# A change to a kernel

A Trainium2 kernel in raw Bass. Each change is traced through the code before it is run; then its result is given, and at the end why.

## The inputs

From the reference program:

~~~python
kernel_name = 'mk_gnn_preln_d4_gnn_r64_111ab1'
~~~

The reference program's inputs, by name, type and shape:

~~~text
x: float32 [100000, 64]
src: int32 [50000]
dst: int32 [50000]
edge_type_16: int32 [50000]
L0_gnn_weight: float32 [16, 64, 64]
L1_gnn_Wl: float32 [3, 64, 64]
L1_gnn_Wr: float32 [3, 64, 64]
L1_gnn_b: float32 [3, 64]
L2_gnn_weight1: float32 [64, 64]
L2_gnn_weight2: float32 [64, 64]
L3_gnn_Wl1: float32 [128, 64]
L3_gnn_bl1: float32 [128]
L3_gnn_Wr1: float32 [128, 64]
L3_gnn_br1: float32 [128]
L3_gnn_att1: float32 [4, 32]
L3_gnn_bias1: float32 [128]
L3_gnn_Wl2: float32 [64, 128]
L3_gnn_bl2: float32 [64]
L3_gnn_Wr2: float32 [64, 128]
L3_gnn_br2: float32 [64]
L3_gnn_att2: float32 [1, 64]
L3_gnn_bias2: float32 [64]
~~~

## The kernel

This version passes the check below. Parts that the changes do not touch are left out, as marked.

~~~python
from contextlib import ExitStack
import numpy as np
import concourse.bass as bass
from concourse import mybir
ALU = mybir.AluOpType
ACT = mybir.ActivationFunctionType
F32 = mybir.dt.float32
F16 = mybir.dt.float16
BF16 = mybir.dt.bfloat16
I32 = mybir.dt.int32
AX_X = mybir.AxisListType.X
P = 128
N = 100000
E = 50000
D = 64
D2 = 2 * D
C = 28
CHUNKS = 14
TURNS = CHUNKS // 2
TILES = C * CHUNKS
ROWS = P * TILES
G4 = 4
GROUPS = C // G4
PC = 14
PCHUNKS = TILES // PC
NP_ = 125
NT = N // NP_
NC = 16
# ... lines 29 to 33 left out
HI = (N >> 8) + 1
# ... lines 35 to 58 left out
def build_program(nc, x, src, dst, etype, w0, wl, wr, wb, w1, w2, gwl1, gbl1, gwr1, gbr1, gatt1, gbias1,
                  gwl2, gbl2, gwr2, gbr2, gatt2, gbias2, out):
    with ExitStack() as ctx:
# ... lines 62 to 65 left out
        def rows(name, width=D):
            return dram(name, [P, TILES * width])
        def by_row(t, width=D):
# ... lines 69 to 87 left out
        first_seg, last_seg, first_tail = edges("first_seg"), edges("last_seg"), edges("first_tail")
        inv_in, rs_in, rs_src, rs_dst = edges("inv_in"), edges("rs_in"), edges("rs_src"), edges("rs_dst")
        etf = edges("etf")
        tmp = edges("tmp")
        srci, dsti = edges("srci", I32), edges("dsti", I32)
        srcq, dstq = edges("srcq", I32), edges("dstq", I32)
        EE = sb("EE", [P, 3 * HEADS, TILES])
# ... lines 95 to 97 left out
        HH = sb("HH", [P, 2, C * D2])
        R = sb("R", [P, 2, C * D2])
        O = sb("O", [P, 2, C * D2])
        PG = sb("PG", [P, 2, PC * D])
        AT = sb("AT", [P, 2, 512])
        SX = sb("SX", [P, 2, 1024])
        XC = sb("XC", [P, C * D])
        SQ = sb("SQ", [P, C * D])
# ... lines 106 to 110 left out
        iota_h = sb("iota_h", [P, HI + 1], F16)
        relc = sb("relc", [P, RELS // 2])
        ones = sb("ones", [3, P], BF16)
        zeroh = sb("zeroh", [P, 512], F16)
# ... lines 115 to 132 left out
        CARRY = sb("CARRY", [P, P])
# ... lines 134 to 138 left out
        PS = ctx.enter_context(nc.psum_tensor("PS", [P, 8, 512], F32))
# ... lines 140 to 149 left out
        s_xn = [sem(f"node_rows_loaded{j}") for j in range(7)]
        s_nvars, s_ndevs, s_nscales = sem("node_variances"), sem("node_deviations"), sem("node_scales")
        s_nh, s_nunit, s_nput, s_nadd = sem("node_h_halves"), sem("node_units_made"), sem("node_units_put"), sem("node_rows_added")
        s_nout = [sem(f"node_rows_stored{j}") for j in range(3)]
        s_rscaled = sem("second_operands_scaled")
        s_hot2, s_counted, s_deg = sem("source_one_hots_made"), sem("sources_counted"), sem("out_degree_step")
# ... lines 156 to 181 left out
        s_turned, s_copied = sem("groups_transposed"), sem("transposed_copied")
        s_mult, s_out = sem("groups_multiplied"), sem("products_copied")
        s_ready, s_done = sem("chunk_ready"), sem("chunk_done")
        s_carry = sem("carry_multiplied")
# ... lines 186 to 213 left out
        CD = C * D
        ALL = GROUPS * CHUNKS
        def edge_units(v):
            made = [("step0", v), ("back2", v - 3)], [("step1", v - 1), ("sum", v - 1), ("back1", v - 2)], [("step2", v - 2), ("back0", v - 1)]
# ... lines 218 to 220 left out
        EDGE_RING = 3
# ... lines 222 to 230 left out
        ident16, types16 = zeroh[:, 512 - P:], tmp[:].bitcast(F16)[:, 0:TILES]
# ... lines 232 to 235 left out
        for i in range(CHUNKS + 2):
            NORMS += [("table0", i - 2)] * (0 <= i - 2 < CHUNKS) + [("h", i + 1)] * (i + 1 < CHUNKS) + [("lone3", i - 1)] * (0 <= i - 1 < CHUNKS)
        NORM_AT = {norm: n for n, norm in enumerate(NORMS)}
# ... lines 239 to 245 stand in the diff
        spare = EE[:].rearrange("p k t -> p (k t)")
        homes = [t[:, NW:NW + NW4] for t in upper] + [spare[:, 4 * NW:4 * NW + NW4], flat[2][:, 400:400 + NW4], flat[2][:, 900:900 + NW4],
                                                      W0[:].rearrange("p j f -> p (j f)")[:, 0:NW4]]
# ... lines 249 to 261 stand in the diff
                         [flat[2][:, k * 512:k * 512 + NW4] for k in range(2)]],
                        [[flat[1][0:NP_, 5 * NW + (5 * b + k) * NC:5 * NW + (5 * b + k + 1) * NC] for k in range(5)] for b in range(2)])
        NSTATS = tmp[0:NP_, 0:6 * NC].rearrange("p (c k) -> p c k", k=6)
# ... lines 265 to 270 stand in the diff
        def early_units(t):
            return node_units(t - 2, 0, EARLY_GROUPS)
        RSTATS = flat[2][:, 0:6 * C].rearrange("p (c k) -> p c k", k=6)
        RLN = [flat[2][:, (6 + k) * C:(7 + k) * C] for k in range(6)]
        RNORMS = len(NORMS)
        by_feature = lambda t: t.rearrange("p (f t) -> p f t", t=C)
# ... lines 277 to 286 stand in the diff
        def slots_at(at):
            return range(-(-at * NSLOTS // (4 * CHUNKS)), -(-(at + 1) * NSLOTS // (4 * CHUNKS)))
        FEATS_AT_ONCE = 8
        INFO_LEFT = TILES - 56
        SP_KEEPS = range(2, 22)
        def kept_rows(turn):
            by_sp = turn in SP_KEEPS
            return (s_pst_sp if by_sp else s_pst)[turn % 2], 16 * sum((at in SP_KEEPS) == by_sp for at in range(turn % 2, turn + 1, 2))
        HOT_COLS = 7
        HOT_BATCHES = TILES // HOT_COLS // 4
        HOT_P = [SX[:].bitcast(F16)[:, b, 0:HOT_COLS * P].rearrange("p (j n) -> p j n", n=P) for b in range(2)]
        HOT_T = [XB[:].bitcast(F16)[:, b, 0:HOT_COLS * TILES].rearrange("p (j n) -> p j n", n=TILES) for b in range(2)]
        HOT_AT = [flat[3][:, b * 2 * HOT_COLS:(b + 1) * 2 * HOT_COLS].rearrange("p (f j) -> p f j", f=2) for b in range(2)]
        SRC_P, SRC_T = EE[:, 8, :], EE[:, 9, :]
        MASKED = [SX[:].rearrange("p b n -> p (b n)"), EE[:, 6:, :].rearrange("p k t -> p (k t)")[:, 0:2048]]
        LAST_PARTS = ((0, 3 * G4), (3 * G4, 2 * G4), (5 * G4, 2 * G4))
# ... lines 303 to 308 stand in the diff
                before[phase, name] = counts.get(name, 0)
                counts[name] = counts.get(name, 0) + n
        plan("prep", patch=16, carry=1, ln=1)
        LAYERS = [f"layer{k}" for k in range(4)]
        for k, layer in enumerate(LAYERS):
            normed = k >= 2
            plan(layer, ld=TURNS * 16, res=normed * TURNS * 16, st=(1 + normed) * TURNS * 16, tot=TURNS * 16, gath=TURNS * 16 * G4,
                 scan=CHUNKS, ready=GROUPS * CHUNKS + 1, group=GROUPS * CHUNKS + 1, done=(CHUNKS + len(LAST_PARTS)) * normed, ln=normed, carry=1,
# ... lines 317 to 328 left out
        SUM_LAG = 2
# ... lines 330 to 333 left out
        XL = [t.rearrange("p b n -> p (b n)") for t in (G[:], XB[:])]
# ... lines 335 to 337 left out
        def chunk(t, c, width):
            return t[:, bass.ds(c * width, width)]
        def over(ap, n):
            return ap.unsqueeze(2).broadcast_to([ap.shape[0], ap.shape[1], n])
        def cut(ap, n=D):
            return ap.rearrange("p (m n) -> p m n", n=n)
        def paired(eng, turns, body, start=0):
            with eng.Fori(start, turns) as it:
                for b in range(2):
                    body(2 * it + b, it, b)
# ... lines 348 to 358 left out
        def _(sp):
# ... lines 360 to 364 left out
            for to, of, loaded in ((dsti, dst, s_dst), (srci, src, s_in), (tmp[:].bitcast(I32), etype, s_in)):
                for first, end in ((0, EVEN), (EVEN, FULL)):
                    sp.dma_start(to[first:end, :], of[first * TILES:end * TILES].rearrange("(p t) -> p t", t=TILES)).then_inc(loaded, 16)
                sp.dma_start(to[FULL:P, 0:REST], of[FULL * TILES:E].rearrange("(p t) -> p t", p=1)).then_inc(loaded, 16)
# ... lines 369 to 386 left out
            def load_x(i):
# ... lines 388 to 390 left out
                sp.dma_start(XS[k], chunk(xsrc, i, CD)).then_inc(s_x[k], 16)
            def load_xd(i):
                for b in range(2):
                    sp.wait_ge(*kept_rows(PCHUNKS + 2 * i + b))
                sp.dma_start(XD, chunk(xdst, i, CD)).then_inc(s_xd, 16)
            def keep(name, to, i, of):
                sp.dma_start(chunk(to, i, CD), of).then_inc(s_kept[name][i % 2], 16)
# ... lines 398 to 401 left out
            for i in range(CHUNKS + 2):
# ... lines 403 to 424 left out
                if 0 <= chained < CHUNKS:
                    sp.wait_ge(s_added, chained + 1)
                    sp.dma_start(chunk(resid[0], chained, CD), XD).then_inc(s_kept_res, 16)
            for name in s_kept:
                for b in range(2):
                    sp.wait_ge(s_kept[name][b], 16 * TURNS)
# ... lines 431 to 433 left out
            sp.dma_start(states_l2[ROWS:ROWS + 1, :], XC[0:1, 0:D]).then_inc(s_lone, 16)
# ... lines 435 to 437 left out
            def products_out(phase):
                def wait(i, b):
                    sp.wait_ge(s_out, before[phase, "group"] + AHEAD + GROUPS * (i + 1))
# ... lines 441 to 443 left out
                    sp.wait_ge(s_done, before[phase, "done"] + 1 + i)
                return wait
            def patched(phase, n):
# ... lines 447 to 453 stand in the diff
            def early_nodes(t):
# ... lines 455 to 462 stand in the diff
                def right_in(i, b):
                    sp.dma_start(cut(HH[:, b, :], D2)[:, :, D:], cut(chunk(table[k], i, CD))).then_inc(s_ld[b], 16)
                def residual_in(i, b):
                    sp.dma_start(XB[:, b, :], chunk(resid[k - 2], i, CD)).then_inc(s_res[b], 16)
                def states_out(i, b):
                    sp.dma_start(chunk(table[k + 1], i, CD), O[:, b, 0:CD]).then_inc(s_st[b], 16)
                    if normed:
                        sp.dma_start(chunk(resid[k - 1], i, CD), XB[:, b, :]).then_inc(s_st[b], 16)
                def stored(b, turns):
                    sp.wait_ge(s_st[b], before[layer, "st"] + 16 * kept * turns)
                def body(i, b, last_it, first=False, more=True):
                    sp.wait_ge(s_scan, before[layer, "scan"] + 1 + i)
                    sp.dma_start(chunk(total[k + 1], i, CD), R[:, b, 0:CD]).then_inc(s_tot[b], 16)
                    if normed and not first:
                        sp.wait_ge(s_done, before[layer, "done"] + i)
                        states_out(i - 1, 1 - b)
                    if more:
                        sp.wait_ge(s_copied, before[layer, "group"] + GROUPS * (i + 1))
                        right_in(i + 2, b)
                    if not normed:
                        sp.wait_ge(s_out, before[layer, "group"] + AHEAD + GROUPS * (i + 1))
                        states_out(i, b)
                    elif not first and not (isinstance(i, int) and i == CHUNKS - 1):
                        stored(1 - b, last_it + 1)
                        residual_in(i + 1, 1 - b)
                for b in range(2):
# ... lines 489 to 513 stand in the diff
                    sp.wait_ge(s_tot[b], before[layer, "tot"] + 16 * (TURNS + 1))
                    stored(b, TURNS)
                if k == 3:
                    for j in range(3):
                        sp.wait_ge(s_nout[j], 16 * len(range(j, EARLY, 3)))
# ... lines 519 to 522 left out
            def att1_states(i, b):
                sp.dma_start(XB[:, b, :], chunk(table[4], i * (-1) + (CHUNKS - 1), CD)).then_inc(s_ld[b], 16)
            def att1_turn(i, it, b, more=True):
# ... lines 526 to 529 left out
                sp.dma_start(chunk(xl1, i * (-1) + (CHUNKS - 1), 2 * CD), O[:, b, :]).then_inc(s_st[b], 16)
# ... lines 531 to 533 left out
            for b in range(2):
                att1_turn(CHUNKS - 2 + b, None, b, more=False)
                sp.wait_ge(s_st[b], before["att1", "st"] + 16 * TURNS)
            barrier()
            def load_sums(i, b):
                sp.dma_start(XL[b], chunk(xl1, i, 2 * CD)).then_inc(s_ld[b], 16)
# ... lines 540 to 542 left out
            def sums(i, it, b, more=True):
# ... lines 544 to 546 left out
                sp.dma_start(chunk(total_g1, i, 2 * CD), R[:, b, :]).then_inc(s_st[b], 16)
                products_out("sum1")(i, b)
                sp.dma_start(chunk(table_l2, i, CD), O[:, b, 0:CD]).then_inc(s_rows[b], 16)
                sp.dma_start(chunk(table_r2, i, CD), O[:, b, CD:]).then_inc(s_rows[b], 16)
            paired(sp, TURNS - 1, sums)
            for b in range(2):
                sums(CHUNKS - 2 + b, TURNS - 1, b, more=False)
                sp.wait_ge(s_rows[b], 32 * (TURNS + 1))
                sp.wait_ge(s_st[b], before["sum1", "st"] + 16 * TURNS)
# ... lines 556 to 563 left out
            def dst_rows(i, b):
                sp.dma_start(XB[:, b, :], chunk(table_r2, CHUNKS - 1 - i, CD)).then_inc(s_ld[b], 16)
# ... lines 566 to 569 left out
            for i in range(CHUNKS):
# ... lines 571 to 574 left out
                sp.dma_start(chunk(xl2, CHUNKS - 1 - i, CD), NEAR[i % 4]).then_inc(s_kept_near[i % 4], 16)
# ... lines 576 to 603 left out
        def _(pool):
# ... lines 605 to 675 left out
            def keep_rows(turn):
                b, to = turn % 2, (xsrc, xdst)[turn // PCHUNKS]
# ... lines 678 to 719 left out
            for k, layer in enumerate(LAYERS):
                normed = k >= 2
# ... lines 722 to 775 left out
        def _(dve):
# ... lines 777 to 779 left out
            def col(k):
                return cols[:, k:k + 1]
# ... lines 782 to 991 left out
            def by_parts(out_, in0, in1, op, size=G4):
                n = out_.shape[1]
                for at in range(0, n, size):
                    some = slice(at, min(at + size, n))
                    last = tt(out_[:, some], in0[:, some], in1[:, some], op)
                return last
# ... lines 998 to 1042 left out
            def beside(i, g):
                now, chained, summed = i + 1, i - 1, i - 2
                if g == 0 and 0 <= summed < CHUNKS:
                    dve.wait_ge(s_added, summed + 1)
                    stats("table0", summed, XD)
                if g == 1:
                    if 0 <= summed < CHUNKS:
                        scale("table0", summed)
                    if now < CHUNKS:
                        dve.wait_ge(s_x[now % 3], 16 * (now // 3 + 1))
                        stats("h", now, XS[now % 3])
                if g == 2 and now < CHUNKS:
                    scale("h", now)
                if not 0 <= chained < CHUNKS:
                    return
                if 2 <= g <= 4:
                    sum_messages(chained, (range(0, 24), range(24, 48), range(48, D))[g - 2])
                if g == 4:
                    add_chain(chained)
                if g == 5:
                    dve.wait_ge(s_chain, chained + 1)
                    stats("lone3", chained, O[:, chained % 2, 0:CD])
                if g == 6:
                    scale("lone3", chained)
                    add_x_of_dst(chained)
# ... lines 1068 to 1165 left out
            def new_states(k, layer, part, i, b, first, n):
                some, rows_ = slice(first, first + n), slice(first * D, (first + n) * D)
# ... lines 1168 to 1170 left out
                dve.wait_ge(s_out, before[layer, "group"] + AHEAD + GROUPS * i + (first + n) // G4)
# ... lines 1172 to 1185 left out
                dve.scalar_tensor_tensor(out=shift, in0=total_, scalar=-0.5, in1=inv, op0=ALU.mult, op1=ALU.mult).then_inc(s_scales, 1)
            def new_first(layer):
                o, xb = FIRST_OUT, FIRST_RESID
# ... lines 1189 to 1196 stand in the diff
                    last = dve.bn_stats(NSTATS[:, j, :], rows_[:, j * D:(j + 1) * D])
                step(last)
                tt(total_n, NSTATS[:, :, 1], NSTATS[:, :, 4], ALU.add)
                tt(spread_n, NSTATS[:, :, 2], NSTATS[:, :, 5], ALU.add)
                step(tt(NDIFF, NSTATS[:, :, 1], NSTATS[:, :, 4], ALU.subtract))
                step(dve.scalar_tensor_tensor(out=NDIFF, in0=NDIFF, scalar=D / 4.0, in1=NDIFF, op0=ALU.mult, op1=ALU.mult))
                tt(spread_n, spread_n, NDIFF, ALU.add).then_inc(s_nvars, 1)
            def node_scale(k):
                total_n, _, dev_n, inv_n, shift_n = nodes(k).norms[k % 2]
                dve.wait_ge(s_ndevs, k + 1)
                if k >= 2:
                    dve.wait_ge(s_nh, 2 * k - 2)
                step(dve.reciprocal(inv_n, dev_n))
                dve.scalar_tensor_tensor(out=shift_n, in0=total_n, scalar=-0.5, in1=inv_n, op0=ALU.mult, op1=ALU.mult).then_inc(s_nscales, 1)
# ... lines 1211 to 1217 stand in the diff
                if g == 2 and t % 2 == 1 and t // 2 < EARLY:
                    node_scale(t // 2)
                if g == 4 and t % 2 == 0 and 0 <= t // 2 - 4 < EARLY:
                    node_add(t // 2 - 4)
            for b in range(2):
                dve.sem_inc(s_tot[b], 16)
            for k, layer in enumerate(LAYERS):
                normed = k >= 2
                def rows_of(i, it, b, between=None):
# ... lines 1227 to 1229 left out
                    for g in range(GROUPS):
# ... lines 1231 to 1246 left out
                            else:
                                dve.wait_ge(s_ld[b], before[layer, "ld"] + 16 * (it + 1))
                            step(dve.memset(col(SCR), 0.0))
# ... lines 1250 to 1257 stand in the diff
                def source_hots(i):
                    for h in range(2):
                        step(cast(HOT_AT[h], EE[:, 8:10, bass.ds(i * (2 * HOT_COLS) + (k * 2 * HOT_BATCHES + h) * HOT_COLS, HOT_COLS)]))
                        dve.wait_ge(s_counted, i * 2 + (k * 2 * HOT_BATCHES + h + 1))
                        for j in range(HOT_COLS):
                            ts(HOT_P[h][:, j, :], iota_h[:, 0:P], HOT_AT[h][:, 0, j:j + 1], None, ALU.is_equal)
                            last = ts(HOT_T[h][:, j, :], iota_h[:, 0:TILES], HOT_AT[h][:, 1, j:j + 1], None, ALU.is_equal)
                        last.then_inc(s_hot2, 1)
                if k == 2:
                    dve.wait_ge(s_counted, 4 * HOT_BATCHES + AHEAD + 1)
                    ts(SRC_P, PS[:, 0, 0:TILES], 1.0, None, ALU.max).then_inc(s_deg, 1)
# ... lines 1269 to 1280 stand in the diff
                    def turn(i, it, b, last_it):
                        rows_of(i, it, b, lambda: finish(i - 1, last_it, 1 - b))
                    for i in range(1, CHUNKS):
                        turn(i, i // 2, i % 2, (i - 1) // 2)
                    step.reset()
                    patch()
                    dve.wait_ge(s_res[1], before[layer, "res"] + 16 * TURNS)
                    dve.wait_ge(s_done, before[layer, "done"] + CHUNKS - 1)
                    for part, (first, n) in enumerate(LAST_PARTS):
                        new_states(k, layer, CHUNKS - 1 + part, CHUNKS - 1, 1, first, n)
                else:
                    def turn(i, it, b):
# ... lines 1293 to 1299 stand in the diff
                if normed:
                    dve.wait_ge(s_out, before[layer, "group"] + AHEAD + GROUPS * CHUNKS + 1)
                    new_first(layer)
# ... lines 1303 to 1393 left out
            def weights(i, k):
# ... lines 1395 to 1397 left out
                if k == 0:
                    made = ts(z, z, 1e-16, None, ALU.add)
                elif k == 1:
                    made = dve.reciprocal(z, z)
                else:
                    made = tt(some, some, z, ALU.mult)
                made.then_inc(s_rscaled, 1)
            def weigh(n, half):
                i, g = divmod(n, GROUPS)
                b, first = i % 2, g * G4 + half * (G4 // 2)
# ... lines 1408 to 1410 left out
                rows_ = head_rows(XL[b][:, first * D2:(first + G4 // 2) * D2])
# ... lines 1412 to 1435 left out
            for n in range(ALL + SUM_LAG):
                i, g = divmod(n, GROUPS)
                for q in range(G4):
# ... lines 1439 to 1444 left out
                    if q >= 2 and n >= SUM_LAG:
                        made = elu(n - SUM_LAG, slice((q - 2) * 256, (q - 1) * 256))
# ... lines 1447 to 1509 left out
            def weighted2(i, it, b, first=False):
# ... lines 1511 to 1516 left out
                for g in range(GROUPS):
                    rows_, at = slice(g * G4 * D, (g + 1) * G4 * D), bass.ds(i * C + g * G4, G4)
# ... lines 1519 to 1536 left out
        def _(pe):
# ... lines 1538 to 1603 left out
            def edge_unit(stage, u):
                n = UNIT_AT[stage, u]
                bank, k = 5 + n % EDGE_RING, u % 2
# ... lines 1607 to 1643 left out
            pe.matmul(PS[:, 5, 0:D], CARRY[:], LAST[1], start=True, stop=True).then_inc(s_ecarry, 1)
# ... lines 1645 to 1647 left out
            pe.matmul(PS[:, 3, D:3 * D], cols[:, MISS:MISS + 1].broadcast_to([P, P]), WG2[:], start=True, stop=True).then_inc(s_carry, 1)
            barrier()
            def turn(phase, i, b, g, n=G4, freed=None):
                if phase in LAYERS or phase == "sum1":
                    pe.wait_ge(s_ready, before[phase, "ready"] + GROUPS * i + g + 1)
                else:
                    pe.wait_ge(s_ready, before[phase, "ready"] + 1 + i)
                if phase == "att1":
                    pe.wait_ge(s_left, GROUPS * i + g + 1)
                if 2 <= g < GROUPS:
                    pe.wait_ge(*(freed(i, g - 2) if freed else (s_copied, before[phase, "group"] + GROUPS * i + g - 1)))
                k = (g + b * GROUPS) % 2
                for q in range(n):
                    last = pe.transpose(PS[:, 4 + k, q * P:(q + 1) * P], HH[:, b, (g * G4 + q) * D2:(g * G4 + q + 1) * D2], ident[:])
                last.then_inc(s_turned, 1)
            def multiply(phase, i, b, g, weights, bias, width, n=G4, to_bank=None, ready=None):
                k = (g + b * GROUPS) % 2
                at = before[phase, "group"] + GROUPS * i + g
                if ready is None:
                    pe.wait_ge(s_copied, before[phase, "group"] + GROUPS * i + g + 1)
# ... lines 1668 to 1679 left out
            def products(phase, *how, beside=None):
                def body(i, it, b):
                    for g in range(GROUPS + 2):
                        if g < GROUPS:
                            turn(phase, i, b, g)
                        if g >= 2:
                            multiply(phase, i, b, g - 2, *how)
# ... lines 1687 to 1706 stand in the diff
                    for q in range(4):
                        last = pe.transpose(PS[0:NP_, bank, q * P:(q + 1) * P], home.lone[2][k][:, q * NP_:(q + 1) * NP_], ident[:])
                else:
                    which = int(stage[4])
                    pe.wait_ge(s_nput, NODE_AT["turn" if which == 0 else f"step{which - 1}", w] + 1)
                    last = pe.matmul(PS[:, bank, 0:4 * NP_], WS[:, which, :], home.turned[k] if which == 0 else home.lone[which - 1][k],
                                     start=True, stop=True, skip_group_check=True)
                last.then_inc(s_nunit, 1)
# ... lines 1715 to 1728 stand in the diff
                        pe.wait_ge(s_hot2, i * 2 + (k * 2 * HOT_BATCHES + h + 1))
# ... lines 1730 to 1747 stand in the diff
            def sums1(i, b, g):
                k = (g + b * GROUPS) % 2
                at = before["att1", "group"] + GROUPS * i + g
                pe.wait_ge(s_copied, at + 1)
                pe.wait_ge(s_out, at + 1)
                pe.matmul(PS[:, k, :], WG1[:, 0:D2], AT[:, k, :], start=True, stop=True, skip_group_check=True)
                for q in range(G4):
                    last = pe.matmul(PS[:, 6 + k, q * P:(q + 1) * P], AT[:, k, q * P:(q + 1) * P], WG1[:, D2:], start=True, stop=True,
                                     skip_group_check=True)
                last.then_inc(s_mult, 1)
            def scored1(i, b, g):
                k = (g + b * GROUPS) % 2
                pe.wait_ge(s_leaky, GROUPS * i + g + 1)
                for q in range(G4):
                    at = (g * G4 + q) * HEADS
                    last = pe.matmul(PS[:, 2 + b, at:at + HEADS], SX[:, k, q * P:(q + 1) * P], ATTD[:], start=True, stop=True,
                                     skip_group_check=True)
# ... lines 1765 to 1775 left out
            def softmax(heads, at, spread=False):
# ... lines 1777 to 1787 left out
                pe.matmul(PS[:, 2, 0:heads], CARRY[:], tz[:, 4, 0:heads], start=True, stop=True).then_inc(s_sm, 1)
# ... lines 1789 to 1799 left out
            def multiply1(n, width=G4):
                k = n % 2
                pe.wait_ge(s_elu, n + 1 + AHEAD)
                pe.wait_ge(s_out, before["sum1", "group"] + n + 1)
                for q in range(width):
                    pe.matmul(PS[:, 6 + k, q * D2:(q + 1) * D2], ELU[n % 4][:, q * P:(q + 1) * P], WG2[:], start=q == 0, stop=False,
                              skip_group_check=True)
                pe.matmul(cut(PS[:, 6 + k, 0:width * D2], D2)[:, :, D:], ones[:], PARTS[:, 3].unsqueeze(1).broadcast_to([3, width, D]), start=False,
                          stop=True, skip_group_check=True).then_inc(s_mult, 1)
# ... lines 1809 to 1816 left out
            pe.matmul(PS[:, 3, 0:D2], CARRY[:], R[:, 1, (C - 1) * D2:], start=True, stop=True).then_inc(s_carry, 1)
# ... lines 1818 to 1821 left out
            for v in range(NROUNDS):
                for unit in node_units(v):
                    node_unit(*unit)
            barrier()
# ... lines 1826 to 1832 stand in the diff
            barrier = Barrier(act)
            act.wait_ge(s_fill, 6)
            loads = [(W0[r * D:(r + 1) * D], w0.rearrange("(j r) k o -> r k j o", r=2)[r]) for r in range(2)]
# ... lines 1836 to 1838 left out
            loads += [(SQ[:, 0:D], gwl1), (SQ[:, D:D2], gwr1), (SQ[0:D, D2:2 * D2], gwl2), (SQ[D:P, D2:2 * D2], gwr2)]
# ... lines 1840 to 1848 left out
            for to, of in loads:
                act.dma_start(to, of).then_inc(s_w, 16)
# ... lines 1851 to 1855 left out
            with act.Fori(0, HTURNS) as it:
                for b in range(2):
# ... lines 1858 to 1867 left out
                    act.activation(one_, one_, ACT.Relu, bias=onec[:], scale=-1.0).then_inc(s_hot_low, 1)
            barrier()
            def square(n, ln, parts=P):
                act.wait_ge(s_xc, ln)
                act.activation(SQ[0:parts, 0:n * D], XC[0:parts, 0:n * D], ACT.Square).then_inc(s_sq, 1)
# ... lines 1873 to 1879 left out
            def turned(u):
# ... lines 1881 to 1884 left out
                act.copy(AT[:, u % 2, :], PS[:, u % 2, :]).then_inc(s_at, 1)
            def message_out(u):
                act.wait_ge(s_mhalf, 2 * u + 2)
                if u >= 2:
                    act.wait_ge(s_unit, UNIT_AT["sum", u - 2] + 1)
                act.copy(MSG[u % 2], PS[:, 4, 0:256]).then_inc(s_mcopy, 1)
            def put(stage, u):
# ... lines 1892 to 1899 left out
                to = {"sum": R[:, b, 0:CD], "back0": HH[:, b, 0:CD], "back1": HH[:, b, CD:], "back2": O[:, b, 0:CD]}[stage]
# ... lines 1901 to 1919 left out
            def beside(i, g):
                now, chained, summed = i + 1, i - 1, i - 2
                if g == 0 and 0 <= summed < CHUNKS:
                    normal("lone3", summed, 1, O[:, summed % 2, 0:CD], O[:, summed % 2, 0:CD], s_lnorm3)
                if g in (1, 2) and 0 <= summed < CHUNKS:
                    normal("table0", summed, g - 1, XD, R[:, summed % 2, CD:], s_norm0)
                if g in (3, 4) and now < CHUNKS:
                    h_half(now, g - 3)
                if g == 6 and 0 <= chained < CHUNKS:
                    normal("lone3", chained, 0, O[:, chained % 2, 0:CD], O[:, chained % 2, 0:CD], s_lnorm3)
# ... lines 1930 to 1959 left out
            def copy(phase, i, b, g, n=G4):
# ... lines 1961 to 1964 left out
                act.copy(AT[:, k, 0:n * P], PS[:, 4 + k, 0:n * P]).then_inc(s_copied, 1)
            def multiplied(phase, i, g):
                act.wait_ge(s_mult, before[phase, "group"] + GROUPS * i + g + 1 + AHEAD)
            def out_rows(func, free=None):
                def put(phase, i, b, g, n=G4, free=free):
# ... lines 1970 to 1975 left out
            def products(phase, first, put, beside=None):
                def body(i, it, b):
                    for g in range(GROUPS + 2):
                        if g < GROUPS:
                            first(phase, i, b, g)
                        if g >= 2:
                            put(phase, i, b, g - 2)
                        if beside:
                            beside(i, g)
                return body
            def node_put(stage, w):
                n, k = NODE_AT[stage, w], w % 2
                bank, half, home = node_bank(n), (w % 2) * NW // 2, nodes(w // 2)
# ... lines 1989 to 2000 left out
            def node_root(k):
                act.wait_ge(s_nvars, k + 1)
                act.activation(nodes(k).norms[k % 2][2], nodes(k).norms[k % 2][1], ACT.Sqrt, bias=epsc[0:NP_, :], scale=1.0 / D).then_inc(s_ndevs, 1)
            def node_half(k, half, parts=range(2)):
                act.wait_ge(s_nscales, k + 1)
# ... lines 2006 to 2012 stand in the diff
            def early_nodes(t, g):
                units = early_units(t)
                if g < len(units):
                    node_put(*units[g])
                if g == 4 and t % 2 == 0 and t // 2 < EARLY:
                    node_root(t // 2)
                if g in (5, 6) and 1 <= t <= EARLY_GROUPS:
                    node_half((t - 1) // 2, (t - 1) % 2, [g - 5])
            for k, layer in enumerate(LAYERS):
                normed = k >= 2
                def free(i, b):
                    act.wait_ge(s_st[b], before[layer, "st"] + ((i - b) * (8 * (1 + normed)) if not isinstance(i, int) else
# ... lines 2025 to 2036 left out
                def deviations(count, first, n):
                    act.wait_ge(s_vars, normed_at + count)
                    act.activation(RLN[2][:, first:first + n], RLN[1][:, first:first + n], ACT.Sqrt, bias=epsc[:], scale=1.0 / D).then_inc(s_devs, 1)
# ... lines 2040 to 2053 left out
                def first_row():
                    copy(layer, CHUNKS, 0, 0, 1)
                    multiplied(layer, CHUNKS, 0)
                    act.activation(FIRST_OUT, PS[:, 6, 0:D], ACT.Relu if k < 2 else ACT.Identity).then_inc(s_out, 1)
                def normed_last():
                    for part, (first, n) in enumerate(LAST_PARTS):
                        deviations(CHUNKS + part, first, n)
                        act.wait_ge(s_scales, normed_at + CHUNKS + part)
                        normal_rows(1, first, n).then_inc(s_done, 1)
                put = out_rows(ACT.Relu if k < 2 else ACT.Identity, free)
                if k == 2:
                    act.wait_ge(s_deg, 1)
                    act.activation(rs_dst[:], SRC_P, ACT.Sqrt).then_inc(s_deg, 1)
                if k == 3:
                    scaled(0, range(GROUPS))
                    for i in range(CHUNKS):
                        def beside(i, g):
                            if i + 1 < CHUNKS and g < GROUPS:
# ... lines 2072 to 2078 stand in the diff
                elif k == 2:
                    for i in range(CHUNKS):
# ... lines 2081 to 2092 stand in the diff
                barrier()
            def score_sums(phase, i, b, g):
                k = (g + b * GROUPS) % 2
                multiplied(phase, i, g)
                if isinstance(g, int) and g >= 2:
                    act.wait_ge(s_scored, GROUPS * i + g - 1)
                act.activation(SX[:, k, 0:512], PS[:, k, :], ACT.Identity, bias=blc[:, 0:1]).then_inc(s_sums, 1)
            def scores1(i, it, b):
                def left(g):
                    act.wait_ge(s_g[b][g], before["att1", "gath"] + 16 * G4 * (it + 1))
                    some = slice(g * G4, (g + 1) * G4)
                    act.copy(cut(HH[:, b, :], D2)[:, some, 0:D], cut(G[:, b, :])[:, some]).then_inc(s_left, 1)
                def first(phase, i, b, g):
# ... lines 2106 to 2117 left out
            def exponential(n, width=G4):
                some, turned_ = slice(0, width * P), PS[:, TURNED_IN[n % 4], 0:width * P]
                act.wait_ge(s_turned, before["sum1", "group"] + n + 1)
                if n >= 4:
                    act.wait_ge(s_mult, before["sum1", "group"] + AHEAD + n - 3)
                act.activation(ELU[n % 4][:, some], turned_, ACT.Relu, bias=bias1c[:])
                act.wait_ge(s_elu, n + 1)
                act.activation(SX[:, n % 2, some], turned_, ACT.Exp, bias=bias1c[:]).then_inc(s_exp, 1)
            def second_operands(n, width=G4):
# ... lines 2127 to 2130 left out
                act.wait_ge(s_mult, before["sum1", "group"] + n + 1 + AHEAD)
                act.copy(O[:, b, :].rearrange("p (s m f) -> p s m f", s=2, f=D)[:, :, g * G4:g * G4 + width],
                         PS[:, 6 + n % 2, 0:width * D2].rearrange("p (m s f) -> p s m f", s=2, f=D)).then_inc(s_out, 1)
# ... lines 2134 to 2144 left out
            def rest_flags(i):
                act.wait_ge(s_rest, i + 1)
                if i >= 2:
                    act.wait_ge(s_scan2, i - 1)
                at = (CHUNKS - 1 - i) * C
                act.copy(REST[i % 2][:, :, 0:C - 1], rest[:, at:at + C - 1].unsqueeze(1).broadcast_to([P, D, C - 1])).then_inc(s_rest, 1)
            for i in range(2):
                rest_flags(i)
            for k in range(2):
                node_root(EARLY + k)
# ... lines 2155 to 2163 stand in the diff
                if k + 1 < NCHUNKS:
                    node_half(k + 1, v % 2)
                if v % 2 == 1 and k + 3 < NCHUNKS:
# ... lines 2167 to 2188 left out
~~~

## The check

Each version is built for the chip and then run in the instruction-level simulator with its race detector on. The run must end, and the outputs must be finite and agree with the reference within bounds. A version can fail by a data race, a semaphore race, a deadlock, NaN or inf, wrong values, a read of memory that it has not written, or a refusal by the build. The simulator fills memory that was never written with NaN and refuses most reads of bytes that still belong to an earlier tile.

## Change 1, to the kernel above

~~~diff
--- before.py
+++ after.py
@@ -239,7 +239,8 @@
         KIND = {"h": 0, "table0": 1, "lone3": 2}
         flat = [t.rearrange("p b n -> p (b n)") for t in (R[:], O[:], PG[:], fw[:].rearrange("p b f k -> p b (f k)"))]
         NW = NC * D
-        EARLY = 10
+        EARLY = 18
+        RING = 6
         EARLY_GROUPS = 2 * EARLY
         NW4 = 4 * NP_
         upper = [R[:, 0, CD:], R[:, 1, CD:], O[:, 0, CD:], O[:, 1, CD:]]
@@ -249,13 +250,13 @@
         class Nodes:
             def __init__(self, rows_in, halves_, rows_out, turned_, lone_, norms_):
                 self.x, self.h, self.r, self.turned, self.lone, self.norms = rows_in, halves_, rows_out, turned_, lone_, norms_
-        IN_LAYERS = Nodes([t[0:NP_, 0:NW] for t in upper] + [spare[0:NP_, j * NW:(j + 1) * NW] for j in range(3)],
-                          [SX[0:NP_, j, :] for j in range(2)],
-                          [XC[0:NP_, D:D + NW], SQ[0:NP_, D:D + NW], spare[0:NP_, 3 * NW:4 * NW]],
+        IN_LAYERS = Nodes([t[0:NP_, 0:NW] for t in upper] + [spare[0:NP_, j * NW:(j + 1) * NW] for j in range(2)],
+                          [[SX[0:NP_, j, 448:960] for j in range(2)], [t[0:NP_, D + NW:D + NW + 512] for t in (XC, SQ)]],
+                          [XC[0:NP_, D:D + NW], SQ[0:NP_, D:D + NW], spare[0:NP_, 2 * NW:3 * NW]],
                           homes[0:2], [homes[2:4], homes[4:6], homes[6:8]],
                           [[tmp[0:NP_, (7 + 5 * b + k) * NC:(8 + 5 * b + k) * NC] for k in range(5)] for b in range(2)])
         IN_ATT2 = Nodes([flat[0][0:NP_, j * NW:(j + 1) * NW] for j in range(7)],
-                        [flat[1][0:NP_, j * NW:(j + 1) * NW] for j in range(2)],
+                        [[flat[1][0:NP_, (2 * j + h) * NW // 2:(2 * j + h + 1) * NW // 2] for h in range(2)] for j in range(2)],
                         [flat[1][0:NP_, (2 + j) * NW:(3 + j) * NW] for j in range(3)],
                         [AT[:, k, 0:NW4] for k in range(2)],
                         [[SX[:, k, 0:NW4] for k in range(2)], [SX[:, k, 512:512 + NW4] for k in range(2)],
@@ -265,6 +266,13 @@
         NDIFF = tmp[0:NP_, 6 * NC:7 * NC]
         def nodes(k):
             return IN_LAYERS if k < EARLY else IN_ATT2
+        def node_slot_of(k):
+            return k % RING if k < EARLY else (k - EARLY) % 7
+        def node_rows(k):
+            return nodes(k).x[node_slot_of(k)]
+        def node_loads(k):
+            at = node_slot_of(k)
+            return s_xn[at], 16 * sum(node_slot_of(j) == at for j in range(k + 1))
         def node_units(v, first=EARLY_GROUPS, end=NGROUPS):
             made = [("turn", v), ("step0", v - 1), ("step1", v - 2), ("step2", v - 3), ("back", v - 4)]
             return [(stage, first + w) for stage, w in made if 0 <= w < end - first]
@@ -277,10 +285,10 @@
         REST = [by_feature(SQ[:]), by_feature(flat[1][:, 5 * NW + 10 * NC:5 * NW + 10 * NC + CD])]
         NEAR = [G[:, 0, :], G[:, 1, :], HH[:, 0, CD:], HH[:, 1, CD:]]
         NROUNDS = NGROUPS - EARLY_GROUPS + 4
-        EARLY_UNITS = [unit for t in range(2 * CHUNKS) for unit in early_units(t)]
+        EARLY_UNITS = [unit for t in range(4 * CHUNKS) for unit in early_units(t)]
         NODE_UNITS = EARLY_UNITS + [unit for v in range(NROUNDS) for unit in node_units(v)]
         NODE_AT = {unit: n for n, unit in enumerate(NODE_UNITS)}
-        BANKS, EARLY_BANKS = 8, (1, 2, 0)
+        BANKS, EARLY_BANKS = 8, (1, 2, 3)
         def node_bank(n):
             return EARLY_BANKS[n % 3] if n < len(EARLY_UNITS) else (n - len(EARLY_UNITS)) % BANKS
         NSLOTS = NCHUNKS - EARLY + NLAG
@@ -303,6 +311,7 @@
         NORMS_OF_LAYER = CHUNKS - 1 + len(LAST_PARTS)
         FIRST_OUT = flat[2][:, 12 * C:12 * C + D]
         FIRST_RESID = VB[:]
+        CARRIED = PS[:, 5, 0:D]
         counts, before = {}, {}
         def plan(phase, **adds):
             for name, n in adds.items():
@@ -447,7 +456,7 @@
                 sp.wait_ge(s_patched, before[phase, "patched"] + 16 * n)
             x_nodes, out_nodes = (t.rearrange("(p t) f -> p (t f)", p=NP_) for t in (x, out))
             def load_nodes(c):
-                sp.dma_start(nodes(c).x[c % 7], chunk(x_nodes, c, NW)).then_inc(s_xn[c % 7], 16)
+                sp.dma_start(node_rows(c), chunk(x_nodes, c, NW)).then_inc(node_loads(c)[0], 16)
             def store_nodes(c):
                 sp.wait_ge(s_nadd, c + 1)
                 sp.dma_start(chunk(out_nodes, c, NW), nodes(c).r[c % 3]).then_inc(s_nout[c % 3], 16)
@@ -455,8 +464,8 @@
                 c = (t - 9) // 2
                 if t % 2 == 1 and 0 <= c < EARLY:
                     store_nodes(c)
-                    if c + 7 < EARLY:
-                        load_nodes(c + 7)
+                    if c + RING < EARLY:
+                        load_nodes(c + RING)
             def layer_program(k, layer):
                 normed = k >= 2
                 kept = 1 + normed
@@ -489,25 +498,20 @@
                     right_in(b, b)
                     if normed:
                         residual_in(b, b)
-                if k == 2:
-                    for c in range(7):
+                if k == 0:
+                    for c in range(RING):
                         load_nodes(c)
                 body(0, 0, None, first=True)
-                if normed:
-                    for i in range(1, CHUNKS - 3):
-                        early_nodes(CHUNKS * (k - 2) + i - 1)
-                        body(i, i % 2, (i - 1) // 2)
-                    early_nodes(CHUNKS * (k - 2) + CHUNKS - 4)
-                else:
-                    with sp.Fori(0, TURNS - 2) as it:
-                        body(2 * it + 1, 1, it)
-                        body(2 * it + 2, 0, it)
+                for i in range(1, CHUNKS - 3):
+                    early_nodes(CHUNKS * k + i - 1)
+                    body(i, i % 2, (i - 1) // 2)
+                early_nodes(CHUNKS * k + CHUNKS - 4)
                 body(CHUNKS - 3, 1, TURNS - 2)
                 body(CHUNKS - 2, 0, TURNS - 2, more=False)
                 body(CHUNKS - 1, 1, TURNS - 1, more=False)
+                for i in range(CHUNKS - 3, CHUNKS):
+                    early_nodes(CHUNKS * k + i)
                 if normed:
-                    for i in range(CHUNKS - 3, CHUNKS):
-                        early_nodes(CHUNKS * (k - 2) + i)
                     sp.wait_ge(s_done, before[layer, "done"] + NORMS_OF_LAYER)
                     states_out(CHUNKS - 1, 1)
                 for b in range(2):
@@ -1189,8 +1193,8 @@
                 step(tt(xb, xb, o, ALU.add))
                 norm(xb, o, 1, before[layer, "ln"] + 1).then_inc(s_done, 1)
             def node_stats(k):
-                rows_, (total_n, spread_n) = nodes(k).x[k % 7], nodes(k).norms[k % 2][0:2]
-                dve.wait_ge(s_xn[k % 7], 16 * (k // 7 + 1))
+                rows_, (total_n, spread_n) = node_rows(k), nodes(k).norms[k % 2][0:2]
+                dve.wait_ge(*node_loads(k))
                 if k >= 2:
                     dve.wait_ge(s_nscales, k - 1)
                 for j in range(NC):
@@ -1211,7 +1215,7 @@
             def node_add(k):
                 rows_ = nodes(k).r[k % 3]
                 dve.wait_ge(s_nput, NODE_AT["back", 2 * k + 1] + 1)
-                by_parts(cut(rows_), cut(rows_), cut(nodes(k).x[k % 7]), ALU.add).then_inc(s_nadd, 1)
+                by_parts(cut(rows_), cut(rows_), cut(node_rows(k)), ALU.add).then_inc(s_nadd, 1)
             def early_nodes(t, g):
                 if g == 2 and t % 2 == 0 and t // 2 < EARLY:
                     node_stats(t // 2)
@@ -1250,8 +1254,7 @@
                         operands(k, i, b, g).then_inc(s_ready, 1)
                         if g == 1 and between:
                             between()
-                        if normed:
-                            early_nodes(CHUNKS * (k - 2) + i, g)
+                        early_nodes(CHUNKS * k + i, g)
                 def finish(i, it, b):
                     dve.wait_ge(s_res[b], before[layer, "res"] + 16 * (it + 1))
                     new_states(k, layer, i, i, b, 0, C)
@@ -1269,12 +1272,13 @@
                     dve.wait_ge(s_deg, 2)
                     step.reset()
                     step(dve.reciprocal(rs_dst[:], rs_dst[:]))
-                    step(tt(tmp[:], rs_dst[:], first_tail[:], ALU.mult))
-                    step(dve.tensor_reduce(col(RSDST_FT), tmp[:], AX_X, ALU.add))
+                    at_first = SX[:, 0, 0:TILES]
+                    step(tt(at_first, rs_dst[:], first_tail[:], ALU.mult))
+                    step(dve.tensor_reduce(col(RSDST_FT), at_first, AX_X, ALU.add))
                 def patch():
                     dve.wait_ge(s_patch, before[layer, "patch"] + 16 * (2 + normed))
                     dve.wait_ge(s_carry, before[layer, "carry"] + 1)
-                    step(tt(R[:, 0, 0:D], R[:, 0, 0:D], PS[:, 3, 0:D], ALU.add))
+                    step(tt(R[:, 0, 0:D], R[:, 0, 0:D], CARRIED, ALU.add))
                     first_operands(k).then_inc(s_ready, 1)
                 if normed:
                     rows_of(0, 0, 0)
@@ -1293,7 +1297,8 @@
                         step.reset()
                         source_hots(i)
                         rows_of(i, it, b)
-                    paired(dve, TURNS, turn)
+                    for i in range(CHUNKS):
+                        turn(i, i // 2, i % 2)
                 if not normed:
                     step.reset()
                     patch()
@@ -1687,20 +1692,18 @@
                         if beside:
                             beside(i, g)
                 return body
-            def carry(phase, width, at):
-                pe.matmul(PS[:, 3, 0:width], CARRY[:], R[:, 1, at - width:at], start=True, stop=True).then_inc(s_carry, 1)
+            def carry(phase, width, at, to):
+                pe.matmul(to, CARRY[:], R[:, 1, at - width:at], start=True, stop=True, skip_group_check=True).then_inc(s_carry, 1)
             def node_unit(stage, w):
                 n, k = NODE_AT[stage, w], w % 2
                 bank, half, home = node_bank(n), (w % 2) * NW // 2, nodes(w // 2)
                 ring, first = (3, 0) if n < len(EARLY_UNITS) else (BANKS, len(EARLY_UNITS))
                 if n >= first + ring:
                     pe.wait_ge(s_nput, n + 1 - ring)
-                elif first == 0 and bank == 0:
-                    pe.wait_ge(s_deg, 1)
                 if stage == "turn":
                     pe.wait_ge(s_nh, w + 1)
                     for q in range(4):
-                        last = pe.transpose(PS[:, bank, q * NP_:(q + 1) * NP_], home.h[w // 2 % 2][:, half + q * P:half + (q + 1) * P],
+                        last = pe.transpose(PS[:, bank, q * NP_:(q + 1) * NP_], home.h[w // 2 % 2][w % 2][:, q * P:(q + 1) * P],
                                             ident[0:NP_, 0:NP_])
                 elif stage == "back":
                     pe.wait_ge(s_nput, NODE_AT["step2", w] + 1)
@@ -1715,14 +1718,14 @@
             for k, layer in enumerate(LAYERS):
                 how = (WD[:, k, :], PARTS[:, k], D) if k < 3 else (W12[:], None, D)
                 def early_nodes(i, g):
-                    units = early_units(CHUNKS * (k - 2) + i)
+                    units = early_units(CHUNKS * k + i)
                     if g < len(units):
                         node_unit(*units[g])
                 def beside(i, g):
-                    if k >= 2:
-                        early_nodes(i, g)
-                    if isinstance(i, int) and i == CHUNKS - 1 and g == GROUPS - 1:
-                        carry(layer, D, C * D)
+                    early_nodes(i, g)
+                    if i == CHUNKS - 1 and g == GROUPS:
+                        pe.wait_ge(s_copied, before[layer, "group"] + GROUPS * CHUNKS)
+                        carry(layer, D, C * D, CARRIED)
                 made = products(layer, *how, beside=beside)
                 def counted(i, it, b):
                     for h in range(2):
@@ -1730,18 +1733,13 @@
                         for j in range(HOT_COLS):
                             last = pe.matmul(PS[:, 0, 0:TILES], HOT_P[h][:, j, :], HOT_T[h][:, j, :], start=False, stop=False, skip_group_check=True)
                         last.then_inc(s_counted, 1)
+                    if k == 1 and i == CHUNKS - 1:
+                        pe.matmul(PS[:, 0, 0:TILES], zeroh[:, 0:P], iota_h[:, 0:TILES], start=False, stop=True, skip_group_check=True).then_inc(s_counted, 1)
                     made(i, it, b)
                 if k == 0:
                     pe.matmul(PS[:, 0, 0:TILES], zeroh[:, 0:P], iota_h[:, 0:TILES], start=True, stop=False, skip_group_check=True).then_inc(s_counted, AHEAD)
-                if k < 2:
-                    paired(pe, TURNS - 1, counted)
-                    for i in range(CHUNKS - 2, CHUNKS):
-                        counted(i, i // 2, i % 2)
-                else:
-                    for i in range(CHUNKS):
-                        made(i, i // 2, i % 2)
-                if k == 1:
-                    pe.matmul(PS[:, 0, 0:TILES], zeroh[:, 0:P], iota_h[:, 0:TILES], start=False, stop=True, skip_group_check=True).then_inc(s_counted, 1)
+                for i in range(CHUNKS):
+                    (counted if k < 2 else made)(i, i // 2, i % 2)
                 turn(layer, CHUNKS, 0, 0, 1)
                 multiply(layer, CHUNKS, 0, 0, *how, n=1)
                 barrier()
@@ -1826,7 +1824,7 @@
             softmax(1, SM_SECOND)
             barrier()
             barrier()
-            carry("sum2", D, C * D)
+            carry("sum2", D, C * D, PS[:, 3, 0:D])
             barrier()
         @block.scalar
         def _(act):
@@ -2006,7 +2004,8 @@
                 if k >= 2:
                     act.wait_ge(s_nunit, NODE_AT["turn", 2 * k - 3] + 1)
                 for j in range(half * NC // 2 + parts[0] * NC // 4, half * NC // 2 + (parts[-1] + 1) * NC // 4):
-                    last = act.activation(nodes(k).h[k % 2][:, j * D:(j + 1) * D], nodes(k).x[k % 7][:, j * D:(j + 1) * D], ACT.Relu,
+                    at = j - half * NC // 2
+                    last = act.activation(nodes(k).h[k % 2][half][:, at * D:(at + 1) * D], node_rows(k)[:, j * D:(j + 1) * D], ACT.Relu,
                                           bias=nodes(k).norms[k % 2][4][:, j:j + 1], scale=nodes(k).norms[k % 2][3][:, j:j + 1])
                 if parts[-1] == 1:
                     last.then_inc(s_nh, 1)
@@ -2072,7 +2071,7 @@
                                 scaled(i + 1, [g])
                             if i:
                                 normed_before(i, (i - 1) % 2, g)
-                            early_nodes(CHUNKS + i, g)
+                            early_nodes(CHUNKS * 3 + i, g)
                         products(layer, copy, put, beside)(i, i // 2, i % 2)
                     first_row()
                     normed_last()
@@ -2081,12 +2080,15 @@
                         def beside(i, g):
                             if i:
                                 normed_before(i, (i - 1) % 2, g)
-                            early_nodes(i, g)
+                            early_nodes(CHUNKS * 2 + i, g)
                         products(layer, copy, put, beside)(i, i // 2, i % 2)
                     first_row()
                     normed_last()
                 else:
-                    paired(act, TURNS, products(layer, copy, put))
+                    for i in range(CHUNKS):
+                        def beside(i, g):
+                            early_nodes(CHUNKS * k + i, g)
+                        products(layer, copy, put, beside)(i, i // 2, i % 2)
                     first_row()
                 if normed:
                     norm(1, before[layer, "ln"] + 1)
@@ -2155,9 +2157,11 @@
             for half in range(2):
                 node_half(EARLY, half)
             node_root(EARLY + 2)
+            flagged = 2
             for v in range(NROUNDS):
-                if v % 6 == 5 and (v + 7) // 6 < CHUNKS:
-                    rest_flags((v + 7) // 6)
+                while flagged < CHUNKS and slots_at(4 * flagged + 1).start <= v // 2 + 5:
+                    rest_flags(flagged)
+                    flagged += 1
                 for unit in node_units(v):
                     node_put(*unit)
                 k = EARLY + v // 2
~~~

### Trace

1. Hunks, in order.
 - EARLY goes from 10 to 18 and RING=6 is new.
 - `IN_LAYERS` is re-laid over R, O, EE, SX, XC and SQ. `IN_ATT2` halves are split.
 - `node_slot_of`, `node_rows` and `node_loads` are new (`s_xn`).
 - EARLY_UNITS spans 56 turns, and EARLY_BANKS becomes (1,2,3).
 - CARRIED is PSUM bank 5, columns 0:64.
 - SP: load ring of 6, started in layer 0, with the loop unrolled.
 - DVE: stats and adds go by slot and run in all four layers. `tmp` becomes `at_first` in SX. The patch reads CARRIED. Turns are unrolled.
 - PE: carry moves to g==GROUPS behind an `s_copied` wait, the `s_deg` wait is dropped, and the closing count matmul moves.
 - ACT: split halves, early nodes in layers 0 and 1, and the flag schedule of the second attention.

2. Do the new homes overlap the counting data of layers 0 and 1? HOT_P is f16 0:896 of each SX half, so fp32 columns 0:448. The first h set is `SX[0:NP_, j, 448:960]`, which is disjoint and 512 wide. `SRC_P, SRC_T` are EE rows 8 and 9, flat 3136..3920. Node rows take spare 0..2048, the third result 2048..3072, a home 4096..4596. The old range 3072..4096 would have hit them and is gone. HOT_T lies in XB, which no node home uses.

3. XC and SQ have 28*64=1792 columns. Results take 64..1088, the second h set 1088..1600. `square(n, ln, ...)` with one row touches 0:64. R and O upper halves start at 1792 with rows 0..1024 and homes 1024..1524 of 1792, while layer traffic printed uses `R[:, b, 0:CD]` and `O[:, b, 0:CD]`. PG homes are 400..1400; FIRST_OUT is 336..400. Prep's users of these bytes are ahead of the barrier on the printed PE stream. SP's and ACT's sides of that barrier are left out.

4. Is h indexed consistently? ACT writes `h[k % 2][half]` at columns (j - half*8)*64, 0..512. PE reads `h[w // 2 % 2][w % 2][:, q*P:(q+1)*P]`, q=0..3, the same 512. Reuse for k waits `NODE_AT["turn", 2 * k - 3] + 1`, the second half of k-2. That covers both halves.

5. Ring of six in SP. Slot c%6 holds row c; `store_nodes(c)` waits `s_nadd >= c+1`, then `load_nodes(c+6)` overwrites the slot whose last reader is `node_add(c)`. Turns: add(c) is at t=2c+8, the store at t=2c+9, stats of c+6 at t=2c+12. First: c=0 store at t=9, load 6, read at t=12. In layer 0, early_nodes(11..13) come after body(13), so load 7 (t=11) is issued at the layer's end; stats 7 are at t=14, layer 1. Middle: t=25 loads 14, read at t=28, layer 2. Last: add 17 at t=42, store at t=43, within 56 turns. No wait points forward.

6. Load counts: `node_loads(0)` is (s_xn[0],16); k=12 gives 48; k=18 maps to slot 0 with 64; k=24 maps to slot 6 with 16. Each is the total after that load, and the next load on that semaphore follows the add. Both DVE and SP use the function.

7. Result ring r[k%3]: "back" for k starts at t=2k+6 and the store of k-3 is issued at t=2k+3. At t=26, k=10 wants store 7, issued at t=23, before the deferred calls. At t=28, k=11 wants store 8 (t=25), deferred to the end of layer 1. The ACT wait on `s_nout` stands in omitted lines, but no cycle shows. SP's final wait gives 6 stores per j.

8. Unit order: ACT half w runs at t=w+1, PE turn w at t=w+2. Scale k at t=2k+1, g=2 precedes half at g=5; root k at t=2k, g=4 follows stats at g=2. PE unit n waits `s_nput >= n-2`, and ACT puts in the same order at the same (t,g). At most five units per turn fit seven groups.

9. Bank 0 holds open counts through layers 0 and 1; would another unit clear its bits? The Trainium skill says a `first_mm` matmul clears only its own bank's zero region. Units are now in banks 1, 2, 3, so bank 0 is left alone, and the dropped `s_deg` wait guarded only bank 0. The closing matmul moves before `made(13)`; it still follows the last counted batch, and DVE's `4 * HOT_BATCHES + AHEAD + 1` = 56+AHEAD+1 matches.

10. Carry into bank 5. In chunk 13 (b=1), g=6 gives k=(6+7)%2=1, bank 5, which is the latest transpose. Does the carry overwrite it before ACT copies? `pe.wait_ge(s_copied, before[layer, "group"] + GROUPS * CHUNKS)` demands all 98 copies. That copy needs only earlier PE work, so it does not hang. Afterwards `turn(layer, CHUNKS, 0, 0, 1)` uses k=0, bank 4. DVE reads CARRIED after `s_carry`, and bank 5 is next written at g=1 of the next layer, behind the barrier. No other engine touches bank 5 in between, so the collision the Trainium skill describes cannot occur here.

11. Bank 3 also receives `PS[:, 3, D:3 * D]` in prep. Its reader is omitted; `plan("prep", ... carry=1 ...)` suggests it reads inside prep, and att1 writes bank 3 in any case. This rests undecided by print but no fault shows.

12. `at_first` is SX[:,0,0:392], which HOT_P used last; the layer-1 barrier and `s_counted` close the PE reads. It is needed because `tmp[0:125,0:272]` now holds live node statistics at t=28. h lies at 448 and up.

13. Unrolling: SP's Fori gave bodies 1..10, and range(1, 11) gives the same. DVE and PE pass i//2 and i%2. ACT's `free` has an int branch; its tail is omitted for the unnormed layers, though it is the branch layers 2 and 3 take.

14. Flags in att2: NROUNDS is 100-36+4=68. For flag 13, at=53, with NSLOTS=32+NLAG: v//2+5 reaches 38 at most, so NSLOTS up to 40 suffices (NLAG up to 8). At NLAG=4, the start is 35, reached at v=60. For the wait `s_scan2 >= i-1`, DVE has needed slots 5 or 6 fewer than the flag's slot; finished backs reach k about start-8, and adds need about start-10 at NLAG 4. Tight but not circular; NLAG is omitted.

15. Weighing: every printed reuse closes on a wait, and no certain fault was met. The riskiest new access is the carry into bank 5, closed by the `s_copied` wait. Remaining risk is the att2 flag order (a hang) and unseen users of the re-laid bytes. The forecast is that the version passes.

Verdict before the run: it passes the check (chance of passing: 77 in 100).

### Result

The version passed the check. It also gave the right result on a Trainium2 chip.

## Why change 1 passed

A near version failed with a data race:

~~~text
PsumBankConflict: PSUM bank conflict (core 0): Activation READ(PS) and the earlier PE WRITE(PS) both use PSUM bank 7, partitions 0-31, and nothing orders them: the earlier instruction is PE instruction #7479 and engine Activation is only synchronized with PE instructions through #7478.
Prior Instruction I-38468 :  PE Matmult out=[dt.float32@PS_set+3840:[[4096, 128], [1, 64]]] in=[dt.float32@R_set+5312:[[7168, 128], [1, 64]], dt.float32@CARRY_set:[[128, 128], [1, 128]]] start_tensor_calc=True stop_tensor_calc=True tile_size=(128, 128) tile_position=(0, 0)  update:S[carry_multiplied]++1
[cut]
~~~

From that version to this one:

~~~diff
--- before.py
+++ after.py
@@ -312,5 +312,5 @@
         FIRST_OUT = flat[2][:, 12 * C:12 * C + D]
         FIRST_RESID = VB[:]
-        CARRIED = PS[:, 7, 256:256 + D]
+        CARRIED = PS[:, 5, 0:D]
         counts, before = {}, {}
         def plan(phase, **adds):
@@ -1724,5 +1724,6 @@
                 def beside(i, g):
                     early_nodes(i, g)
-                    if i == CHUNKS - 1 and g == GROUPS - 1:
+                    if i == CHUNKS - 1 and g == GROUPS:
+                        pe.wait_ge(s_copied, before[layer, "group"] + GROUPS * CHUNKS)
                         carry(layer, D, C * D, CARRIED)
                 made = products(layer, *how, beside=beside)
@@ -1733,4 +1734,6 @@
                             last = pe.matmul(PS[:, 0, 0:TILES], HOT_P[h][:, j, :], HOT_T[h][:, j, :], start=False, stop=False, skip_group_check=True)
                         last.then_inc(s_counted, 1)
+                    if k == 1 and i == CHUNKS - 1:
+                        pe.matmul(PS[:, 0, 0:TILES], zeroh[:, 0:P], iota_h[:, 0:TILES], start=False, stop=True, skip_group_check=True).then_inc(s_counted, 1)
                     made(i, it, b)
                 if k == 0:
@@ -1738,6 +1741,4 @@
                 for i in range(CHUNKS):
                     (counted if k < 2 else made)(i, i // 2, i % 2)
-                if k == 1:
-                    pe.matmul(PS[:, 0, 0:TILES], zeroh[:, 0:P], iota_h[:, 0:TILES], start=False, stop=True, skip_group_check=True).then_inc(s_counted, 1)
                 turn(layer, CHUNKS, 0, 0, 1)
                 multiply(layer, CHUNKS, 0, 0, *how, n=1)
~~~

The likeliest break is the carry product. Node units now use `EARLY_BANKS = ..., (1, 2, 3)`, so the carry loses bank 3 and must share a bank with the layers' own groups.

The near version put it at `PS[:, 7, 256:256 + D]` and issued it at `g == GROUPS - 1`. The message's `PS_set+3840` is 7*512 + 256, and `R_set+5312` is 3584 + 1728, chunk 13's last column block. At g=6 of chunk 13, PE has just run `multiply` for g=4: k=(4+7)%2=1. The printed `PS[:, 6 + k, ...]` and `PS[:, 6 + n % 2, ...]` elsewhere suggest that products use bank 6+k, so bank 7. The message says Activation is synchronized only through PE #7478, while the carry is #7479. The read is likely that group's copy out; the message does not name its line. Different columns do not help: the PSUM page's rule counts bank and quadrant.

Now `CARRIED = PS[:, 5, 0:D]`, and the carry follows `pe.wait_ge(s_copied, before[layer, "group"] + GROUPS * CHUNKS)`. All 98 copies out of banks 4 and 5 are done before PE writes. DVE reads after `s_carry`. PE's next group takes bank 4 and waits for the `s_ready` that `first_operands` gives after that read; the barrier follows before bank 5 is rewritten.

The trace in hindsight. The forecast was right, and step 10 decided it: the carry into bank 5 and the wait for 98 copies are the real risk and its guard. One phrase there is false: "needs only earlier PE work". ACT's queue also holds waits on stores, `act.wait_ge(s_st[b], ...)` in `free`, and in layers 2 and 3 on DVE, `act.wait_ge(s_vars, ...)`; none of those printed that stand ahead of the 98th copy depends on the carry, so the conclusion stands.

Step 11 (bank 3's prep reader), step 7 (the `s_nout` wait) and step 14 (NLAG, and the slots and adds that DVE needs by then) rested on left-out lines; the pass settles these doubts for this kernel. The other recounted numbers hold: loads 48, 64 and 16, 6 stores per result slot, 68 rounds, flag 13 at slot 35 for NLAG 4.

To carry over. When a PSUM product moves into a bank that other groups share, check that its writer waits for every earlier read of that bank by another engine; disjoint columns in the same bank and quadrant do not make it safe.
